# Embedding tower with NOT, AND and OR networks and top MLP

A Trainium2 kernel in raw Bass, and a series of changes to it. Each change is traced through the code, then its result is given.

The kernel gathers embedding rows for 512 samples, turns them feature-major into `x_hi` and `x_lo`, and runs NOT, AND, OR, mixing and top layers over 8 feature tiles of 128. Except in the transposes and the last matmul, every fp32 operand of the tensor engine is split into a float32r high part, made on the scalar engine, and a remainder, made on the vector engine, and the tensor engine adds three products of them in `mm`. Slots 0 and 1 are transposed on the tensor engine through `tp`; slots 2 to 7 are gathered by quarter rows, so that the 32 by 32 blocks of `dve.transpose` finish the turn into `turned_buf`. The sync engine streams weights through `w_raw`, while the pool engine issues the gathers. Counting semaphores such as `w_ready`, `w_used`, `filled`, `turned` and `evacuated` order all engines.

## The inputs

The reference program's inputs, by name, type and shape:

~~~text
dense_ctx: float32 [512, 16]
ids: int32 [512, 8]
tbl_0: float32 [12500, 1024]
tbl_1: float32 [1250, 1024]
tbl_2: float32 [1000, 1024]
tbl_3: float32 [12500, 1024]
tbl_4: float32 [1000, 1024]
tbl_5: float32 [1250, 1024]
tbl_6: float32 [1250, 1024]
tbl_7: float32 [1250, 1024]
W_top1: float32 [1040, 512]
b_top1: float32 [512]
W_top2: float32 [512, 256]
b_top2: float32 [256]
W_top3: float32 [256, 1]
L0_rec_Wn1: float32 [1024, 1024]
L0_rec_bn1: float32 [1024]
L0_rec_Wn2: float32 [1024, 1024]
L0_rec_bn2: float32 [1024]
L0_rec_Wa1: float32 [2048, 1024]
L0_rec_ba1: float32 [1024]
L0_rec_Wa2: float32 [1024, 1024]
L0_rec_ba2: float32 [1024]
L0_rec_Wo1: float32 [2048, 1024]
L0_rec_bo1: float32 [1024]
L0_rec_Wo2: float32 [1024, 1024]
L0_rec_bo2: float32 [1024]
L0_rec_not_idx: int32 [2]
L0_rec_and_pairs: int32 [2, 2]
L0_rec_or_pairs: int32 [1, 2]
~~~

## The kernel

This version passes the check below.

~~~python
from contextlib import ExitStack
import concourse.bass as bass
from concourse import mybir
P = 128
F32 = mybir.dt.float32
F32R = mybir.dt.float32r
I32 = mybir.dt.int32
ALU = mybir.AluOpType
ACT = mybir.ActivationFunctionType
AX = mybir.AxisListType
SCRATCH = 4096
N_NAT = 6
N_RAW = 4
N_SPLIT = 2
KG = 4
N_SLOTS = 8
N_TURNED = 6
Q = 4
R = P // Q
def logic_tower(nc, dense, ids, fields, table, first_row, Wn1, Wn2, Wa1, Wa2, Wo1, Wo2, Wt1, Wt2, bias_rows, out):
    B, NF = ids.shape
    H = Wn1.shape[0]
    ND = dense.shape[1]
    T1, T2 = Wt1.shape[1], Wt2.shape[1]
    BT, KT = B // P, H // P
    M1, M2 = T1 // P, T2 // P
    N_BIAS = bias_rows.shape[0]
    assert B == 512 and KT == 2 * KG and M1 == KG and NF == 8 and ND <= P
    S_NOT1, S_NOT2, S_AND1, S_OR1, S_MIX, S_TOP1 = (n * KT for n in range(6))
    S_TOP2 = S_TOP1 + M1
    S_Y = S_TOP2 + M2
    G_NOT1, G_NOT2, G_AND1 = 0, 2 * KT, 4 * KT
    G_OR1, G_MIX, G_TOP1 = G_AND1 + 4 * KT, G_AND1 + 8 * KT, G_AND1 + 12 * KT
    G_TOP2 = G_TOP1 + 2 * M1
    C_N1, C_N2, C_A1, C_A2, C_O1, C_O2, C_T1 = (n * KT for n in range(7))
    C_T2 = C_T1 + M1
    C_W3 = C_T2 + M2
    assert N_BIAS == C_W3 + M2
    U_REM = N_SLOTS * BT
    U_PAIR = 2 * BT
    X_USES = [sum(u % N_NAT == n for u in range(U_PAIR)) for n in range(N_NAT)]
    with ExitStack() as ctx:
        def sb(name, shape, dt):
            return ctx.enter_context(nc.sbuf_tensor(name, shape, dt))
        def sem(name):
            return ctx.enter_context(nc.semaphore(name))
        x_hi = sb("x_hi", [P, 4, KT, B], F32R)
        x_lo = sb("x_lo", [P, 4, KT, B], F32R)
        tanh_out = sb("tanh_out", [P, 2, KT, B], F32)
        and_hidden = sb("and_hidden", [P, KT, B], F32)
        nat = sb("nat", [P, N_NAT, H], F32)
        w_raw = sb("w_raw", [P, N_RAW, KG, P], F32)
        w_hi = sb("w_hi", [P, N_SPLIT, KG, P], F32R)
        w_lo = sb("w_lo", [P, N_SPLIT, KG, P], F32R)
        ident = sb("ident", [P, P], F32)
        bias = sb("bias", [P, N_BIAS], F32)
        mix_bias = sb("mix_bias", [P, KT], F32)
        rows_i = sb("rows_i", [P, BT, 2], I32)
        quarter_rows = sb("quarter_rows", [P, BT * Q, N_SLOTS - 2], I32)
        field_rows_i = sb("field_rows_i", [P, BT, NF], I32)
        rem_e = sb("rem_e", [P, NF], F32)
        rem_t = sb("rem_t", [P, 2], F32)
        one_by_count = sb("one_by_count", [P, 1], F32)
        flags = sb("flags", [P, 2, N_SLOTS], I32)
        rem_rows = tanh_out[:, 0, :, :].rearrange("p k b -> p (k b)").rearrange("p (t h) -> p t h", t=BT)
        rem_sum = tanh_out[:, 1, :, :].rearrange("p k b -> p (k b)").rearrange("p (t h) -> p t h", t=BT)
        setup = and_hidden[:, :, :].rearrange("p k b -> p (k b)")
        used = [0]
        def scratch(n, dt=F32):
            at, used[0] = used[0], used[0] + n
            v = setup[:, at:at + n]
            return v if dt == F32 else v.bitcast(dt)
        ids_i = scratch(BT * NF, I32).rearrange("p (t f) -> p t f", t=BT)
        ids_f = scratch(BT * NF).rearrange("p (t f) -> p t f", t=BT)
        fields_i = scratch(N_SLOTS, I32)
        fields_f = scratch(N_SLOTS)
        first_i = scratch(NF, I32)
        first_f = scratch(NF)
        field_no_i = scratch(NF, I32)
        field_no = scratch(NF)
        is_field = scratch(N_SLOTS * NF).rearrange("p (s f) -> p s f", s=N_SLOTS)
        picked = scratch(BT * 2 * NF).rearrange("p (t s f) -> p t s f", t=BT, s=2)
        rows_f = scratch(BT * 2).rearrange("p (t s) -> p t s", t=BT)
        quadrant = scratch(1)
        q_ids_i = scratch(BT * Q * NF, I32).rearrange("p (t f) -> p t f", f=NF)
        q_ids_f = scratch(BT * Q * NF).rearrange("p (t f) -> p t f", f=NF)
        q_picked = scratch(BT * Q * (N_SLOTS - 2) * NF).rearrange("p (t s f) -> p t s f", f=NF, s=N_SLOTS - 2)
        q_rows_f = scratch(BT * Q * (N_SLOTS - 2)).rearrange("p (t s) -> p t s", s=N_SLOTS - 2)
        is_not = scratch(3 * N_SLOTS).rearrange("p (a s) -> p a s", a=3)
        paired = scratch(NF)
        remains = scratch(NF)
        no_not = scratch(NF)
        pair_of = scratch(2 * N_SLOTS * NF).rearrange("p (a s f) -> p a s f", a=2, s=N_SLOTS)
        other = scratch(4)
        bias_raw = scratch(P)
        assert used[0] <= KT * B
        dense_nat = nat[:, 4, 0:BT * P].rearrange("p (t d) -> p t d", t=BT)
        dense_w = nat[:, 5, 0:T1]
        TAIL_W, TAIL_X = KT - 2, KT - 1
        top_out = tanh_out[:, 1, 0:M2, :]
        y_row = tanh_out[0:1, 1, M2, :]
        mm = ctx.enter_context(nc.psum_tensor("mm", [P, 2, 2, B], F32))
        tp = ctx.enter_context(nc.psum_tensor("tp", [P, 2, KT, P], F32))
        quarters = table.rearrange("r (i c) -> (r i) c", i=Q)
        def raw_buf(u):
            return u % 2
        def turned_buf(u):
            n = (u - U_PAIR) % N_TURNED
            if n >= N_TURNED - 2:
                return tp[:, n - (N_TURNED - 2), :, :]
            return nat[:, 2 + n, :].rearrange("p (k b) -> p k b", k=KT)
        def by_tile(rows):
            return rows.rearrange("p (c k) -> p k c", k=KT)
        rem_dram = nc.dram_tensor("rem_dram", [P, BT, H], F32, kind="Internal").ap()
        ids_in = sem("ids_in")
        fields_in = sem("fields_in")
        first_in = sem("first_in")
        q_ids_in = sem("q_ids_in")
        bias_in = sem("bias_in")
        dense_in = sem("dense_in")
        dense_w_in = sem("dense_w_in")
        nat_in = [sem(f"nat_in{n}") for n in range(N_NAT)]
        rem_in = [sem(f"rem_in{n}") for n in range(BT)]
        raw_in = [sem(f"raw_in{n}") for n in range(N_RAW)]
        const_made = sem("const_made")
        setup_step = sem("setup_step")
        rows_ready = sem("rows_ready")
        flags_ready = sem("flags_ready")
        bias_turned = sem("bias_turned")
        bias_ready = sem("bias_ready")
        rem_used = sem("rem_used")
        rem_stored = sem("rem_stored")
        rem_back = sem("rem_back")
        tail_zeroed = sem("tail_zeroed")
        tail_turned = sem("tail_turned")
        tail_hi = sem("tail_hi")
        tail_ready = sem("tail_ready")
        w_hi_ready = sem("w_hi_ready")
        w_ready = sem("w_ready")
        w_used = sem("w_used")
        transposed = sem("transposed")
        turned = sem("turned")
        fill_hi = sem("fill_hi")
        filled = sem("filled")
        pair_hi = sem("pair_hi")
        pair_lo = sem("pair_lo")
        act_step = sem("act_step")
        evac_act = sem("evac_act")
        and_hi = sem("and_hi")
        and_ready = sem("and_ready")
        mix_step = sem("mix_step")
        mix_sum = sem("mix_sum")
        evacuated = sem("evacuated")
        y_done = sem("y_done")
        y_ready = sem("y_ready")
        stored = sem("stored")
        block = ctx.enter_context(nc.Block())
        @block.sync
        def _(sp):
            def granule(w, k_tile, m, g, q):
                if not (isinstance(g, int) and g < N_RAW):
                    sp.wait_ge(w_ready, g - N_RAW + 1)
                src = w[k_tile * P:(k_tile + KG) * P, bass.ds(m * P, P)].rearrange("(k p) n -> p k n", p=P)
                sp.dma_start(w_raw[:, q, :, :], src).then_inc(raw_in[q], 16)
            def two_steps(parts, g0, i):
                for n in range(2 * len(parts)):
                    half, part = divmod(n, len(parts))
                    w, k_tile = parts[part]
                    granule(w, k_tile, i * 2 + half, i * (2 * len(parts)) + (g0 + n), (g0 + n) % N_RAW)
            not1 = [(Wn1, 0), (Wn1, KG)]
            two_steps(not1, G_NOT1, 0)
            with sp.Fori(1, KT // 2) as i:
                two_steps(not1, G_NOT1, i)
            with sp.Fori(0, KT // 2) as i:
                two_steps([(Wn2, 0), (Wn2, KG)], G_NOT2, i)
            for n in range(8):
                granule(Wa1, (n // 4 * 2 + n % 2) * KG, n // 2 % 2, G_AND1 + n, (G_AND1 + n) % N_RAW)
            with sp.Fori(1, KT // 2) as i:
                two_steps([(Wa1, n * KG) for n in range(4)], G_AND1, i)
            with sp.Fori(0, KT // 2) as i:
                two_steps([(Wo1, n * KG) for n in range(4)], G_OR1, i)
            with sp.Fori(0, KT // 2) as i:
                two_steps([(Wa2, 0), (Wa2, KG), (Wo2, 0), (Wo2, KG)], G_MIX, i)
            with sp.Fori(0, M1 // 2) as i:
                two_steps([(Wt1, 0), (Wt1, KG)], G_TOP1, i)
            for m in range(M2):
                granule(Wt2, 0, m, G_TOP2 + m, (G_TOP2 + m) % N_RAW)
            sp.wait_ge(y_ready, 1)
            sp.dma_start(out.rearrange("b o -> o b"), y_row).then_inc(stored, 16)
            sp.wait_ge(stored, 16)
        @block.gpsimd
        def _(pool):
            pool.iota(field_no_i, pattern=[[1, NF]], base=0, channel_multiplier=0).then_inc(const_made, 1)
            pool.memset(ident[:, :], 0.0).then_inc(const_made, 1)
            pool.memset(rem_sum, 0.0).then_inc(const_made, 1)
            pool.wait_ge(const_made, 3)
            pool.affine_select(out=ident[:, :], in_=ident[:, :], compare_op=ALU.not_equal, fill=1.0, base=0,
                               pattern=[[-1, P]], channel_multiplier=1).then_inc(const_made, 1)
            def gather(rows, tab, index, signal):
                pool.indirect_dma_start(rows, None, tab,
                                        bass.IndirectOffsetOnAxis(ap=index, axis=0)).then_inc(signal, 16)
            def gather_quarters(u):
                slot, bt = divmod(u, BT)
                if u < U_PAIR + 2:
                    pool.wait_ge(transposed, U_PAIR)
                else:
                    pool.wait_ge(turned, u - U_PAIR - 1)
                for g in range(Q):
                    n = bt * Q + g
                    gather(nat[:, raw_buf(u), g * (H // Q):(g + 1) * (H // Q)], quarters,
                           quarter_rows[:, n, slot - 2:slot - 1], nat_in[raw_buf(u)])
            pool.wait_ge(rows_ready, 1)
            for u in range(U_PAIR):
                slot, bt = divmod(u, BT)
                if u >= N_NAT:
                    pool.wait_ge(transposed, u - N_NAT + 1)
                gather(nat[:, u % N_NAT, :], table, rows_i[:, bt, slot:slot + 1], nat_in[u % N_NAT])
            pool.wait_ge(rows_ready, 3)
            for f in range(NF):
                for bt in range(BT):
                    if f:
                        pool.wait_ge(rem_used, (f - 1) * BT + bt + 1)
                    gather(rem_rows[:, bt, :], table, field_rows_i[:, bt, f:f + 1], rem_in[bt])
                if f == 0:
                    gather_quarters(U_PAIR)
                    gather_quarters(U_PAIR + 1)
            pool.wait_ge(rem_used, NF * BT)
            pool.dma_start(rem_dram, rem_sum).then_inc(rem_stored, 16)
            for u in range(U_PAIR + 2, U_REM):
                gather_quarters(u)
            pool.wait_ge(filled, U_REM)
            pool.wait_ge(rem_stored, 16)
            pool.dma_start(nat[:, 0:BT, :], rem_dram).then_inc(rem_back, 16)
            pool.memset(nat[:, BT:BT + 2, 0:B], 0.0).then_inc(tail_zeroed, 1)
            pool.wait_ge(tail_zeroed, 1)
            pool.dma_start(dense_nat[:, :, 0:ND], dense.rearrange("(t p) d -> p t d", p=P)).then_inc(dense_in, 16)
            pool.dma_start(dense_w[0:ND, :], Wt1[H:H + ND, :]).then_inc(dense_w_in, 16)
        @block.tensor
        def _(pe):
            def transpose_rows(rows, n):
                for k in range(KT):
                    last = pe.transpose(tp[:, n % 2, k, :], by_tile(rows)[:, k, :], ident[:, :])
                last.then_inc(transposed, 1)
            def transpose_not(u):
                pe.wait_ge(nat_in[u % N_NAT], 16 * (u // N_NAT + 1))
                if u >= 2:
                    pe.wait_ge(filled, u - 1)
                transpose_rows(nat[:, u % N_NAT, :], u)
            def transpose_rem(bt):
                pe.wait_ge(rem_back, 16)
                pe.wait_ge(filled, U_REM + max(bt - 1, 0))
                transpose_rows(nat[:, bt, :], bt)
            def products(bank, wh, wl, x, k, first, last):
                for j, buf in enumerate(x):
                    pe.matmul(bank[:, j, :], wh, x_hi[:, buf, k, :], start=first, stop=False)
                    pe.matmul(bank[:, j, :], wh, x_lo[:, buf, k, :], start=False, stop=False)
                for j, buf in enumerate(x):
                    ins = pe.matmul(bank[:, j, :], wl, x_hi[:, buf, k, :], start=False, stop=last)
                return ins
            def step(t, g, parity, operands, before=None, after=None, q0=0, dense_m=None):
                bank = mm[:, parity, :, :]
                pe.wait_ge(evacuated, t - 1) if not (isinstance(t, int) and t < 2) else None
                if dense_m is not None:
                    pe.wait_ge(tail_ready, 2)
                    cols = slice(dense_m * P, (dense_m + 1) * P)
                    products(bank, x_hi[:, 1, TAIL_W, cols], x_lo[:, 1, TAIL_W, cols], (1,), TAIL_X, True, False)
                n = sum(size for _, size in operands)
                tiles = [(x, k) for x, size in operands for k in range(size)]
                for at, (x, k) in enumerate(tiles):
                    if at % KG == 0:
                        pe.wait_ge(w_ready, g + at // KG + 1)
                    if before and at in before:
                        pe.wait_ge(*before[at])
                    q = (q0 + at // KG) % N_SPLIT
                    ins = products(bank, w_hi[:, q, at % KG, :], w_lo[:, q, at % KG, :], x, k,
                                   at == 0 and dense_m is None, at == n - 1)
                    if at % KG == KG - 1:
                        ins.then_inc(w_used, 1)
                    if after and at in after:
                        transpose_rem(after[at])
            def stage(t0, g0, operands, first, last, before=None):
                granules = sum(size for _, size in operands) // KG
                with pe.Fori(first, last) as i:
                    for half in range(2):
                        step(i * 2 + (t0 + half), i * (2 * granules) + (g0 + half * granules), half, operands, before)
            pe.wait_ge(bias_in, 16)
            pe.wait_ge(const_made, 4)
            pe.transpose(mm[:, 0, 0, 0:N_BIAS], bias_raw[0:N_BIAS, :], ident[0:N_BIAS, 0:N_BIAS]).then_inc(bias_turned, 1)
            for u in range(BT):
                transpose_not(u)
            pe.wait_ge(bias_ready, 1)
            for x in range(2):
                pe.wait_ge(filled, (x + 1) * BT)
                for k in range(KT):
                    q, kk = divmod(k, KG)
                    pe.wait_ge(w_ready, q + 1)
                    ins = products(mm[:, 0, x:x + 1, :], w_hi[:, q, kk, :], w_lo[:, q, kk, :], (x,), k,
                                   k == 0, k == KT - 1)
                    if x == 1 and kk == KG - 1:
                        ins.then_inc(w_used, 1)
                    if x == 0 and k % 2 == 0:
                        transpose_not(BT + k // 2)
            nots = [((0, 1), KT)]
            step(1, G_NOT1 + 2, 1, nots)
            stage(S_NOT1, G_NOT1, nots, 1, KT // 2)
            stage(S_NOT2, G_NOT2, [((2, 3), KT)], 0, KT // 2, {KT - 1: (evacuated, S_NOT2)})
            for n in range(4):
                half, parity = divmod(n, 2)
                if half == 0:
                    pe.wait_ge(evacuated, S_AND1 + parity - 1)
                elif parity == 0:
                    pe.wait_ge(filled, U_PAIR + 4 * BT)
                for k in range(KT):
                    g, kk = G_AND1 + 2 * n + k // KG, k % KG
                    pe.wait_ge(w_ready, g + 1) if kk == 0 else None
                    pe.wait_ge(pair_lo, 2 * k + 2) if n == 0 else None
                    ins = products(mm[:, parity, :, :], w_hi[:, g % N_SPLIT, kk, :], w_lo[:, g % N_SPLIT, kk, :],
                                   (2 * half, 2 * half + 1), k, half == 0 and k == 0, half == 1 and k == KT - 1)
                    if kk == KG - 1:
                        ins.then_inc(w_used, 1)
            stage(S_AND1, G_AND1, [((0, 1), KT), ((2, 3), KT)], 1, KT // 2)
            stage(S_OR1, G_OR1, [((0,), KT), ((1,), KT)], 0, KT // 2,
                  {0: (filled, U_REM - BT), KT: (filled, U_REM)})
            mixed = [((2,), KT), ((3,), KT)]
            before = {KT - 1: (and_ready, KT), 2 * KT - 1: (evacuated, S_MIX)}
            step(S_MIX, G_MIX, 0, mixed, before, after={KT + 2 * n: n for n in range(BT)})
            pe.wait_ge(dense_in, 16)
            pe.wait_ge(filled, U_REM + BT - 1)
            for bt in range(BT):
                last = pe.transpose(tp[:, 0, bt, :], dense_nat[:, bt, :], ident[:, :])
            last.then_inc(tail_turned, 1)
            step(S_MIX + 1, G_MIX + 4, 1, mixed, before)
            stage(S_MIX, G_MIX, mixed, 1, KT // 2, before)
            for m in range(M1):
                step(S_TOP1 + m, G_TOP1 + 2 * m, m % 2, [((0,), KT)], {KT - 1: (evacuated, S_TOP1)}, dense_m=m)
            for m in range(M2):
                step(S_TOP2 + m, G_TOP2 + m, m % 2, [((1,), KG)], {KG - 1: (evacuated, S_TOP2)}, q0=m)
            for m in range(M2):
                pe.wait_ge(evac_act, S_TOP2 + m + 1)
                last = pe.matmul(mm[0:1, 0, 0, :], bias[:, C_W3 + m:C_W3 + m + 1], top_out[:, m, :],
                                 start=m == 0, stop=m == M2 - 1)
            last.then_inc(y_done, 1)
        def column(c, m):
            return bias[:, bass.ds(m + c, 1)]
        def tile(t, m):
            return t[:, bass.ds(m, 1), :].rearrange("p k b -> p (k b)")
        @block.scalar
        def _(act):
            act.dma_start(ids_i, ids.rearrange("(t p) f -> p t f", p=P)).then_inc(ids_in, 16)
            act.dma_start(fields_i, fields.partition_broadcast(P)).then_inc(fields_in, 16)
            act.dma_start(first_i, first_row.partition_broadcast(P)).then_inc(first_in, 16)
            act.dma_start(bias_raw[0:N_BIAS, :], bias_rows).then_inc(bias_in, 16)
            for i in range(Q):
                act.dma_start(q_ids_i[i * R:(i + 1) * R, :, :],
                              ids.rearrange("(t r) f -> r t f", r=R)).then_inc(q_ids_in, 16)
            def split(c, i=0, per=0):
                g = i * per + c
                act.wait_ge(raw_in[c % N_RAW], i * (16 * (per // N_RAW)) + 16 * (c // N_RAW + 1))
                if c >= N_SPLIT:
                    act.wait_ge(w_used, g - N_SPLIT + 1)
                act.activation(w_hi[:, c % N_SPLIT, :, :], w_raw[:, c % N_RAW, :, :], ACT.Copy).then_inc(w_hi_ready, 1)
            def fill(u, buf):
                slot, bt = divmod(u, BT)
                to = x_hi[:, buf, :, bt * P:(bt + 1) * P]
                if slot < 2:
                    act.wait_ge(transposed, u + 1)
                    act.activation(to, tp[:, u % 2, :, :], ACT.Copy).then_inc(fill_hi, 1)
                    return
                act.wait_ge(turned, u - U_PAIR + 1)
                if slot < 4:
                    with act.If(is_not_field[slot] == 0):
                        act.activation(to, turned_buf(u), ACT.Copy).then_inc(fill_hi, 1)
                    with act.Else():
                        act.sem_inc(fill_hi, 1)
                    return
                with act.If(is_not_field[slot] == 0):
                    act.activation(to, turned_buf(u), ACT.Copy).then_inc(fill_hi, 1)
                with act.Else():
                    of = tanh_out[:, bass.ds(which_not[slot], 1), :, bt * P:(bt + 1) * P]
                    act.activation(to, of.rearrange("p a k b -> p (a k) b"), ACT.Copy).then_inc(fill_hi, 1)
            def to_hidden(bufs, c):
                def evac(m, t, parity):
                    n = len(bufs)
                    for j in range(n):
                        act.activation(mm[:, parity, j, :], mm[:, parity, j, :], ACT.Relu,
                                       bias=column(c, m)).then_inc(act_step, 1)
                    act.wait_ge(act_step, act_base[c] + m * n + n)
                    for j, buf in enumerate(bufs):
                        last = act.activation(tile(x_hi[:, buf, :, :], m), mm[:, parity, j, :], ACT.Copy)
                    last.then_inc(evac_act, 1)
                return evac
            act_base = {C_N1: 0, C_O1: 2 * KT, C_T1: 3 * KT}
            def not2_evac(m, t, parity):
                act.wait_ge(rem_stored, 16)
                for j in range(2):
                    last = act.activation(tile(tanh_out[:, j, :, :], m), mm[:, parity, j, :], ACT.Tanh,
                                          bias=column(C_N2, m))
                last.then_inc(evac_act, 1)
                act.wait_ge(evac_act, t + 1)
                for buf in range(2):
                    with act.If(is_not_field[2 + buf] == 1):
                        of = tanh_out[:, bass.ds(which_not[2 + buf], 1), m, :]
                        act.activation(x_hi[:, buf, m, :], of.rearrange("p a b -> p (a b)"), ACT.Copy).then_inc(pair_hi, 1)
                    with act.Else():
                        act.sem_inc(pair_hi, 1)
            def and_evac(m, t, parity):
                act.activation(tile(and_hidden, m), mm[:, parity, 0, :], ACT.Relu, bias=column(C_A1, m))
                act.activation(mm[:, parity, 1, :], mm[:, parity, 1, :], ACT.Relu,
                               bias=column(C_A1, m)).then_inc(evac_act, 1)
            def or_evac(m, t, parity):
                act.activation(tile(x_hi[:, 2, :, :], m), tile(and_hidden, m), ACT.Copy).then_inc(and_hi, 1)
                to_hidden((3,), C_O1)(m, t, parity)
            def mix_evac(m, t, parity):
                act.wait_ge(mix_sum, m + 1)
                act.activation(tile(x_hi[:, 0, :, :], m), tile(tanh_out[:, 0, :, :], m), ACT.Copy,
                               scale=one_by_count[:, 0:1]).then_inc(evac_act, 1)
            def step(i, half, t0, g0, granules, evac):
                per = 2 * granules
                c = g0 + half * granules
                for n in range(2, granules + 2):
                    split(c + n, i, per)
                act.wait_ge(w_used, i * per + c + granules)
                evac(i * 2 + half, i * 2 + (t0 + half), half)
            def stage(t0, g0, granules, evac, first=0, last=KT // 2):
                with act.Fori(first, last) as i:
                    for half in range(2):
                        step(i, half, t0, g0, granules, evac)
            split(0)
            split(1)
            for u in range(2 * BT):
                fill(u, u // BT)
            act.wait_ge(bias_ready, 1)
            stage(S_NOT1, G_NOT1, 2, to_hidden((2, 3), C_N1))
            act.wait_ge(flags_ready, 1)
            is_not_field = {s: act.value_load(flags[0:1, 0, s:s + 1], min_val=0, max_val=1) for s in range(2, N_SLOTS)}
            which_not = {s: act.value_load(flags[0:1, 1, s:s + 1], min_val=0, max_val=1) for s in range(2, N_SLOTS)}
            for m in range(KT):
                c = G_NOT2 + 2 * m
                split(c + 2)
                split(c + 3)
                act.wait_ge(w_used, c + 2)
                not2_evac(m, S_NOT2 + m, m % 2)
                for u in range(U_PAIR + 2 * m, U_PAIR + 2 * m + 2) if m < BT else ():
                    fill(u, u // BT - 2)
            fill(16, 2), fill(17, 2), fill(18, 2), fill(19, 2)
            split(G_AND1 + 2)
            fill(20, 3), fill(21, 3)
            split(G_AND1 + 3)
            fill(22, 3), fill(23, 3)
            for n in range(4, 7):
                split(G_AND1 + n)
            act.wait_ge(w_used, G_AND1 + 6)
            and_evac(0, S_AND1, 0)
            for n in range(7, 10):
                split(G_AND1 + n)
            act.wait_ge(w_used, G_AND1 + 8)
            and_evac(1, S_AND1 + 1, 1)
            stage(S_AND1, G_AND1, 4, and_evac, 1, KT // 2 - 1)
            step(KT // 2 - 1, 0, S_AND1, G_AND1, 4, and_evac)
            split(G_OR1 - 2)
            split(G_OR1 - 1)
            act.wait_ge(w_used, G_OR1 - 2)
            for u in range(6 * BT, 7 * BT):
                fill(u, 0)
            split(G_OR1)
            for u in range(7 * BT, 8 * BT):
                fill(u, 1)
            split(G_OR1 + 1)
            act.wait_ge(w_used, G_OR1)
            and_evac(KT - 1, S_OR1 - 1, 1)
            stage(S_OR1, G_OR1, 4, or_evac)
            step(0, 0, S_MIX, G_MIX, 4, mix_evac)
            act.wait_ge(tail_turned, 1)
            act.activation(x_hi[:, 1, TAIL_X, :], tp[:, 0, 0:BT, :].rearrange("p t b -> p (t b)"),
                           ACT.Copy).then_inc(tail_hi, 1)
            act.wait_ge(dense_w_in, 16)
            act.activation(x_hi[:, 1, TAIL_W, :], dense_w, ACT.Copy).then_inc(tail_hi, 1)
            step(0, 1, S_MIX, G_MIX, 4, mix_evac)
            stage(S_MIX, G_MIX, 4, mix_evac, 1)
            for m in range(M1):
                c = G_TOP1 + 2 * m
                split(c + 2)
                split(c + 3)
                act.wait_ge(w_used, c + 2)
                to_hidden((1,), C_T1)(m, S_TOP1 + m, m % 2)
            for m in range(M2):
                act.wait_ge(w_used, G_TOP2 + m + 1)
                act.activation(top_out[:, m, :], mm[:, m, 0, :], ACT.Relu, bias=column(C_T2, m)).then_inc(evac_act, 1)
            act.wait_ge(y_done, 1)
            act.activation(y_row, mm[0:1, 0, 0, :], ACT.Copy).then_inc(y_ready, 1)
        @block.vector
        def _(dve):
            done = [0]
            def link(ins):
                done[0] += 1
                ins.then_inc(setup_step, 1)
                dve.wait_ge(setup_step, done[0])
            dve.wait_ge(fields_in, 16)
            dve.wait_ge(const_made, 3)
            dve.tensor_copy(fields_f, fields_i).then_inc(setup_step, 1)
            dve.tensor_copy(field_no, field_no_i).then_inc(setup_step, 1)
            dve.wait_ge(ids_in, 16)
            dve.wait_ge(first_in, 16)
            dve.tensor_copy(ids_f, ids_i).then_inc(setup_step, 1)
            done[0] = 3
            link(dve.tensor_copy(first_f, first_i))
            dve.tensor_tensor(ids_f, ids_f, first_f.unsqueeze(1).to_broadcast([P, BT, NF]), ALU.add).then_inc(setup_step, 1)
            done[0] = 5
            link(dve.tensor_tensor(is_field, fields_f.unsqueeze(2).to_broadcast([P, N_SLOTS, NF]),
                                   field_no.unsqueeze(1).to_broadcast([P, N_SLOTS, NF]), ALU.is_equal))
            link(dve.tensor_tensor(picked, is_field[:, 0:2, :].unsqueeze(1).to_broadcast([P, BT, 2, NF]),
                                   ids_f.unsqueeze(2).to_broadcast([P, BT, 2, NF]), ALU.mult))
            link(dve.tensor_reduce(rows_f, picked, AX.X, ALU.add))
            dve.tensor_copy(rows_i[:, :, :], rows_f).then_inc(rows_ready, 1)
            dve.tensor_copy(field_rows_i[:, :, :], ids_f).then_inc(rows_ready, 1)
            NS = N_SLOTS - 2
            dve.wait_ge(q_ids_in, 16 * Q)
            for i in range(Q):
                dve.memset(quadrant[i * R:(i + 1) * R, :], float(i)).then_inc(setup_step, 1)
            done[0] += Q
            link(dve.tensor_copy(q_ids_f, q_ids_i))
            link(dve.tensor_tensor(q_ids_f, q_ids_f, first_f.unsqueeze(1).to_broadcast([P, BT * Q, NF]), ALU.add))
            link(dve.tensor_tensor(q_picked, is_field[:, 2:N_SLOTS, :].unsqueeze(1).to_broadcast([P, BT * Q, NS, NF]),
                                   q_ids_f.unsqueeze(2).to_broadcast([P, BT * Q, NS, NF]), ALU.mult))
            link(dve.tensor_reduce(q_rows_f, q_picked, AX.X, ALU.add))
            dve.tensor_scalar(quarter_rows[:, :, :], q_rows_f, float(Q), quadrant[:, 0:1], ALU.mult,
                              ALU.add).then_inc(rows_ready, 1)
            link(dve.tensor_reduce(paired, is_field[:, 2:N_SLOTS, :].rearrange("p s f -> p f s"), AX.X, ALU.max))
            link(dve.tensor_scalar(remains, paired, -1.0, 1.0, ALU.mult, ALU.add))
            link(dve.tensor_reduce(other[:, 0:1], remains, AX.X, ALU.add))
            link(dve.tensor_scalar(other[:, 0:1], other[:, 0:1], float((N_SLOTS - 2) // 2), None, ALU.add))
            dve.reciprocal(one_by_count[:, :], other[:, 0:1]).then_inc(setup_step, 1)
            done[0] += 1
            link(dve.tensor_tensor(no_not, is_field[:, 0, :], is_field[:, 1, :], ALU.max))
            link(dve.tensor_scalar(no_not, no_not, -1.0, 1.0, ALU.mult, ALU.add))
            link(dve.tensor_tensor(rem_e[:, :], remains, no_not, ALU.mult))
            for a in range(2):
                last = dve.tensor_tensor(pair_of[:, a, :, :], is_field,
                                         is_field[:, a, :].unsqueeze(1).to_broadcast([P, N_SLOTS, NF]), ALU.mult)
            link(last)
            link(dve.tensor_reduce(is_not[:, 0:2, :], pair_of, AX.X, ALU.add))
            dve.tensor_tensor(flags[:, 0, :], is_not[:, 0, :], is_not[:, 1, :], ALU.max).then_inc(setup_step, 1)
            done[0] += 1
            link(dve.tensor_scalar(flags[:, 1, :], is_not[:, 0, :], -1.0, 1.0, ALU.mult, ALU.add))
            link(dve.tensor_tensor(pair_of[:, 0, 0:2, :], is_field[:, 0:2, :],
                                   remains.unsqueeze(1).to_broadcast([P, 2, NF]), ALU.mult))
            link(dve.tensor_reduce(rem_t[:, :], pair_of[:, 0, 0:2, :], AX.X, ALU.add))
            link(dve.tensor_scalar(other[:, 1:2], is_not[:, 0, 1:2], -1.0, 1.0, ALU.mult, ALU.add))
            link(dve.tensor_tensor(rem_t[:, 1:2], rem_t[:, 1:2], other[:, 1:2], ALU.mult))
            dve.sem_inc(flags_ready, 1)
            dve.wait_ge(bias_turned, 1)
            link(dve.tensor_copy(bias[:, :], mm[:, 0, 0, 0:N_BIAS]))
            dve.scalar_tensor_tensor(mix_bias[:, :], bias[:, C_A2:C_A2 + KT], 2.0, bias[:, C_O2:C_O2 + KT],
                                     ALU.mult, ALU.add).then_inc(bias_ready, 1)
            def split(c, i=0, per=0):
                dve.wait_ge(w_hi_ready, i * per + c + 1)
                dve.tensor_tensor(w_lo[:, c % N_SPLIT, :, :], w_raw[:, c % N_RAW, :, :],
                                  w_hi[:, c % N_SPLIT, :, :].bitcast(F32), ALU.subtract).then_inc(w_ready, 1)
            def turn(u):
                n = u - U_PAIR
                dve.wait_ge(nat_in[raw_buf(u)], 16 * X_USES[raw_buf(u)] + 16 * Q * (n // 2 + 1))
                if n >= N_TURNED:
                    dve.wait_ge(filled, u - N_TURNED + 1)
                dve.transpose(turned_buf(u).rearrange("p k (g r) -> p g k r", g=Q),
                              nat[:, raw_buf(u), :].rearrange("p (g c k) -> p g k c", g=Q, k=KT)).then_inc(turned, 1)
            def fill(u, buf):
                slot, bt = divmod(u, BT)
                cols = slice(bt * P, (bt + 1) * P)
                to, hi = x_lo[:, buf, :, cols], x_hi[:, buf, :, cols].bitcast(F32)
                dve.wait_ge(fill_hi, u + 1)
                if slot < 2:
                    dve.tensor_tensor(to, tp[:, u % 2, :, :], hi, ALU.subtract).then_inc(filled, 1)
                    return
                if slot < 4:
                    with dve.If(is_not_field[slot] == 0):
                        dve.tensor_tensor(to, turned_buf(u), hi, ALU.subtract).then_inc(filled, 1)
                    with dve.Else():
                        dve.sem_inc(filled, 1)
                    return
                with dve.If(is_not_field[slot] == 0):
                    dve.tensor_tensor(to, turned_buf(u), hi, ALU.subtract).then_inc(filled, 1)
                with dve.Else():
                    of = tanh_out[:, bass.ds(which_not[slot], 1), :, cols].rearrange("p a k b -> p (a k) b")
                    dve.tensor_tensor(to, of, hi, ALU.subtract).then_inc(filled, 1)
            def lo_part(buf, m, src):
                return dve.tensor_tensor(tile(x_lo[:, buf, :, :], m), src,
                                         tile(x_hi[:, buf, :, :], m).bitcast(F32), ALU.subtract)
            def to_hidden(bufs):
                def evac(m, t, parity):
                    dve.wait_ge(evac_act, t + 1)
                    for j, buf in enumerate(bufs):
                        last = lo_part(buf, m, mm[:, parity, j, :])
                    last.then_inc(evacuated, 1)
                return evac
            def not2_evac(m, t, parity):
                dve.wait_ge(evac_act, t + 1)
                dve.sem_inc(evacuated, 1)
                for buf in range(2):
                    dve.wait_ge(pair_hi, 2 * m + buf + 1)
                    with dve.If(is_not_field[2 + buf] == 1):
                        of = tanh_out[:, bass.ds(which_not[2 + buf], 1), m, :]
                        dve.tensor_tensor(x_lo[:, buf, m, :], of.rearrange("p a b -> p (a b)"),
                                          x_hi[:, buf, m, :].bitcast(F32), ALU.subtract).then_inc(pair_lo, 1)
                    with dve.Else():
                        dve.sem_inc(pair_lo, 1)
            def and_evac(m, t, parity):
                dve.wait_ge(evac_act, t + 1)
                dve.tensor_tensor(tile(and_hidden, m), tile(and_hidden, m), mm[:, parity, 1, :],
                                  ALU.add).then_inc(evacuated, 1)
            def or_evac(m, t, parity):
                t0, t1 = tile(tanh_out[:, 0, :, :], m), tile(tanh_out[:, 1, :, :], m)
                dve.tensor_scalar(t0, t0, rem_t[:, 0:1], None, ALU.mult).then_inc(mix_step, 1)
                dve.wait_ge(and_hi, m + 1)
                lo_part(2, m, tile(and_hidden, m)).then_inc(and_ready, 1)
                dve.wait_ge(mix_step, m + 1)
                dve.scalar_tensor_tensor(t0, t1, rem_t[:, 1:2], t0, ALU.mult, ALU.add)
                to_hidden((3,))(m, t, parity)
            def mix_evac(m, t, parity):
                z = tile(tanh_out[:, 0, :, :], m)
                dve.wait_ge(w_used, mix_used(m))
                dve.scalar_tensor_tensor(z, mm[:, parity, 0, :], mix_bias[:, bass.ds(m, 1)], z, ALU.add,
                                         ALU.add).then_inc(mix_sum, 1)
                dve.wait_ge(evac_act, t + 1)
                dve.scalar_tensor_tensor(tile(x_lo[:, 0, :, :], m), z, one_by_count[:, 0:1],
                                         tile(x_hi[:, 0, :, :], m).bitcast(F32), ALU.mult,
                                         ALU.subtract).then_inc(evacuated, 1)
            def mix_used(m):
                return m * 4 + (G_MIX + 4)
            def step(i, half, t0, g0, granules, evac):
                per = 2 * granules
                c = g0 + half * granules
                for n in range(2, granules + 2):
                    split(c + n, i, per)
                evac(i * 2 + half, i * 2 + (t0 + half), half)
            def stage(t0, g0, granules, evac, first=0, last=KT // 2):
                with dve.Fori(first, last) as i:
                    for half in range(2):
                        step(i, half, t0, g0, granules, evac)
            def not1_evac(m, t, parity):
                to_hidden((2, 3))(m, t, parity)
                if not isinstance(m, int) or m:
                    dve.wait_ge(rem_used, m * BT)
                for bt in range(BT):
                    dve.wait_ge(rem_in[bt], m * 16 + 16)
                    dve.scalar_tensor_tensor(rem_sum[:, bt, :], rem_rows[:, bt, :], rem_e[:, bass.ds(m, 1)],
                                             rem_sum[:, bt, :], ALU.mult, ALU.add).then_inc(rem_used, 1)
            split(0)
            split(1)
            for u in range(2 * BT):
                fill(u, u // BT)
            step(0, 0, S_NOT1, G_NOT1, 2, not1_evac)
            step(0, 1, S_NOT1, G_NOT1, 2, not1_evac)
            stage(S_NOT1, G_NOT1, 2, not1_evac, 1)
            is_not_field = {s: dve.value_load(flags[0:1, 0, s:s + 1], min_val=0, max_val=1) for s in range(2, N_SLOTS)}
            which_not = {s: dve.value_load(flags[0:1, 1, s:s + 1], min_val=0, max_val=1) for s in range(2, N_SLOTS)}
            turn_at = [(8, 9), (10, 11), (12, 13), (14, 15), (16, 17), (18, 19), (20,), (21,)]
            for m in range(KT):
                split(G_NOT2 + 2 * m + 2)
                split(G_NOT2 + 2 * m + 3)
                not2_evac(m, S_NOT2 + m, m % 2)
                for u in turn_at[m]:
                    turn(u)
                for u in range(U_PAIR + 2 * m, U_PAIR + 2 * m + 2) if m < BT else ():
                    fill(u, u // BT - 2)
            fill(16, 2), fill(17, 2)
            turn(22)
            fill(18, 2), fill(19, 2)
            split(G_AND1 + 2)
            turn(23)
            fill(20, 3), fill(21, 3)
            split(G_AND1 + 3)
            fill(22, 3), fill(23, 3)
            for n in range(4, 7):
                split(G_AND1 + n)
            and_evac(0, S_AND1, 0)
            for n in range(7, 10):
                split(G_AND1 + n)
            and_evac(1, S_AND1 + 1, 1)
            turn(24)
            for m in range(2, KT - 1):
                step(m // 2, m % 2, S_AND1, G_AND1, 4, and_evac)
                turn(23 + m)
            split(G_OR1 - 2)
            split(G_OR1 - 1)
            fill(24, 0), fill(25, 0)
            turn(30)
            fill(26, 0), fill(27, 0)
            split(G_OR1)
            turn(31)
            for u in range(28, 32):
                fill(u, 1)
            split(G_OR1 + 1)
            and_evac(KT - 1, S_OR1 - 1, 1)
            dve.wait_ge(evacuated, S_OR1)
            stage(S_OR1, G_OR1, 4, or_evac)
            split(G_MIX + 2)
            split(G_MIX + 3)
            dve.wait_ge(evacuated, S_MIX)
            for bt in range(BT):
                part = tanh_out[:, 0, :, bt * P:(bt + 1) * P]
                dve.wait_ge(transposed, U_PAIR + bt + 1)
                dve.tensor_tensor(part, part, tp[:, bt % 2, :, :], ALU.add).then_inc(filled, 1)
            split(G_MIX + 4)
            split(G_MIX + 5)
            dve.wait_ge(filled, U_REM + BT)
            mix_evac(0, S_MIX, 0)
            dve.wait_ge(tail_hi, 1)
            dve.tensor_tensor(x_lo[:, 1, TAIL_X, :], tp[:, 0, 0:BT, :].rearrange("p t b -> p (t b)"),
                              x_hi[:, 1, TAIL_X, :].bitcast(F32), ALU.subtract).then_inc(tail_ready, 1)
            dve.wait_ge(tail_hi, 2)
            dve.tensor_tensor(x_lo[:, 1, TAIL_W, :], dense_w, x_hi[:, 1, TAIL_W, :].bitcast(F32),
                              ALU.subtract).then_inc(tail_ready, 1)
            step(0, 1, S_MIX, G_MIX, 4, mix_evac)
            stage(S_MIX, G_MIX, 4, mix_evac, 1)
            for m in range(M1):
                c = G_TOP1 + 2 * m
                split(c + 2) if c + 2 < G_TOP2 + M2 else None
                split(c + 3) if c + 3 < G_TOP2 + M2 else None
                to_hidden((1,))(m, S_TOP1 + m, m % 2)
def kernel(dense_ctx, ids, tbl_0, tbl_1, tbl_2, tbl_3, tbl_4, tbl_5, tbl_6, tbl_7, W_top1, b_top1, W_top2, b_top2,
           W_top3, L0_rec_Wn1, L0_rec_bn1, L0_rec_Wn2, L0_rec_bn2, L0_rec_Wa1, L0_rec_ba1, L0_rec_Wa2, L0_rec_ba2,
           L0_rec_Wo1, L0_rec_bo1, L0_rec_Wo2, L0_rec_bo2, L0_rec_not_idx, L0_rec_and_pairs, L0_rec_or_pairs):
    import numpy as np
    import concourse.bacc as bacc
    from concourse.bass_utils import run_bass_kernel_spmd
    tables = [tbl_0, tbl_1, tbl_2, tbl_3, tbl_4, tbl_5, tbl_6, tbl_7]
    sizes = [t.shape[0] for t in tables]
    H_TILES = tbl_0.shape[1] // P
    arrays = {
        "dense": dense_ctx,
        "ids": ids,
        "fields": np.concatenate([np.ravel(L0_rec_not_idx), np.ravel(np.transpose(L0_rec_and_pairs)),
                                  np.ravel(L0_rec_or_pairs)]),
        "table": np.concatenate(tables).reshape(-1, H_TILES, P).transpose(0, 2, 1).reshape(-1, H_TILES * P),
        "first_row": np.array([sum(sizes[:n]) for n in range(len(sizes))], np.int32),
        "Wn1": L0_rec_Wn1, "Wn2": L0_rec_Wn2, "Wa1": L0_rec_Wa1, "Wa2": L0_rec_Wa2,
        "Wo1": L0_rec_Wo1, "Wo2": L0_rec_Wo2, "Wt1": W_top1, "Wt2": W_top2,
        "bias_rows": np.concatenate([L0_rec_bn1, L0_rec_bn2, L0_rec_ba1, L0_rec_ba2, L0_rec_bo1, L0_rec_bo2,
                                     b_top1, b_top2, np.ravel(W_top3)]).reshape(-1, P),
    }
    arrays = {k: np.ascontiguousarray(v) for k, v in arrays.items()}
    nc = bacc.Bacc("TRN2", target_bir_lowering=False, num_devices=1, dynamic_dma_scratch_size=SCRATCH)
    aps = {k: nc.dram_tensor(k, v.shape, mybir.dt.from_np(v.dtype), kind="ExternalInput").ap()
           for k, v in arrays.items()}
    out = nc.dram_tensor("out", (ids.shape[0], 1), F32, kind="ExternalOutput").ap()
    logic_tower(nc, *aps.values(), out)
    return run_bass_kernel_spmd(nc, [arrays], core_ids=[0]).results[0]["out"]
~~~

## The check

Each version is built for the chip and then run in the instruction-level simulator with its race detector on. The run must end, and the outputs must be finite and agree with the reference within bounds. A version can fail by a data race (a PSUM bank conflict among them), a semaphore race, a deadlock, NaN or inf, wrong values, a read of memory that it has not written, or a refusal by the build. The simulator fills memory that was never written with NaN and refuses most reads of bytes that still belong to an earlier tile.

## Change 1, to the kernel above

~~~diff
--- before.py
+++ after.py
@@ -61,6 +61,8 @@
         rem_e = sb("rem_e", [P, NF], F32)
         rem_t = sb("rem_t", [P, 2], F32)
         one_by_count = sb("one_by_count", [P, 1], F32)
+        idle_act = sb("idle_act", [P, (U_REM - U_PAIR) // 3 + 2 * KT], F32)
+        idle_dve = sb("idle_dve", [P, (U_REM - U_PAIR) // 3 + 2 * KT], F32)
         flags = sb("flags", [P, 2, N_SLOTS], I32)
         rem_rows = tanh_out[:, 0, :, :].rearrange("p k b -> p (k b)").rearrange("p (t h) -> p t h", t=BT)
         rem_sum = tanh_out[:, 1, :, :].rearrange("p k b -> p (k b)").rearrange("p (t h) -> p t h", t=BT)
@@ -359,6 +361,10 @@
                 if c >= N_SPLIT:
                     act.wait_ge(w_used, g - N_SPLIT + 1)
                 act.activation(w_hi[:, c % N_SPLIT, :, :], w_raw[:, c % N_RAW, :, :], ACT.Copy).then_inc(w_hi_ready, 1)
+            idle = iter(range(idle_act.shape[1]))
+            def nothing(signal):
+                n = next(idle)
+                act.activation(idle_act[:, n:n + 1], ident[:, 0:1], ACT.Copy).then_inc(signal, 1)
             def fill(u, buf):
                 slot, bt = divmod(u, BT)
                 to = x_hi[:, buf, :, bt * P:(bt + 1) * P]
@@ -371,7 +377,7 @@
                     with act.If(is_not_field[slot] == 0):
                         act.activation(to, turned_buf(u), ACT.Copy).then_inc(fill_hi, 1)
                     with act.Else():
-                        act.sem_inc(fill_hi, 1)
+                        nothing(fill_hi)
                     return
                 with act.If(is_not_field[slot] == 0):
                     act.activation(to, turned_buf(u), ACT.Copy).then_inc(fill_hi, 1)
@@ -402,7 +408,7 @@
                         of = tanh_out[:, bass.ds(which_not[2 + buf], 1), m, :]
                         act.activation(x_hi[:, buf, m, :], of.rearrange("p a b -> p (a b)"), ACT.Copy).then_inc(pair_hi, 1)
                     with act.Else():
-                        act.sem_inc(pair_hi, 1)
+                        nothing(pair_hi)
             def and_evac(m, t, parity):
                 act.activation(tile(and_hidden, m), mm[:, parity, 0, :], ACT.Relu, bias=column(C_A1, m))
                 act.activation(mm[:, parity, 1, :], mm[:, parity, 1, :], ACT.Relu,
@@ -563,6 +569,10 @@
                     dve.wait_ge(filled, u - N_TURNED + 1)
                 dve.transpose(turned_buf(u).rearrange("p k (g r) -> p g k r", g=Q),
                               nat[:, raw_buf(u), :].rearrange("p (g c k) -> p g k c", g=Q, k=KT)).then_inc(turned, 1)
+            idle = iter(range(idle_dve.shape[1]))
+            def nothing(signal):
+                n = next(idle)
+                dve.memset(idle_dve[:, n:n + 1], 0.0).then_inc(signal, 1)
             def fill(u, buf):
                 slot, bt = divmod(u, BT)
                 cols = slice(bt * P, (bt + 1) * P)
~~~

In the `Else` branches of `fill` and `not2_evac` on the scalar engine, `act.sem_inc` becomes a one-column copy from `ident` into `idle_act`; the vector engine gains a `nothing` that is not yet called. Two things are to be checked: whether every read of `ident` by `nothing` is ordered after the `affine_select` that finishes it, and whether `idle_act` has a separate column for each call of `nothing`.

`pool.affine_select` finishes `ident` and carries the fourth increment of `const_made`. It is issued behind `pool.wait_ge(const_made, 3)`, so a count of 4 exists only once it has completed. The tensor engine passes `pe.wait_ge(const_made, 4)` before its first transpose, and each `transpose_rows` adds one to `transposed`. The scalar engine first runs `fill` for `u` from 0 to 7, each behind `act.wait_ge(transposed, u + 1)`, and meets `nothing` only afterwards, in the loop over `m` that calls `not2_evac`. Every read of `ident[:, 0:1]` therefore follows the finished write, and the transposes that share `ident` only read it.

`idle_act` has (32 - 8) // 3 + 2 * 8 = 24 columns. `fill` calls `nothing` for slots 2 and 3 over 4 batch tiles, 8 times; `not2_evac` calls it for 2 buffers in each of 8 trips of a Python loop, 16 times. `next(idle)` is drawn while the kernel is built, so the 24 calls take columns 0 to 23 once each. Either branch still adds exactly one to `fill_hi` or `pair_hi`.

Verdict: it passes the check.

Result: the version passed the check.

## Change 2, to the kernel above

~~~diff
--- before.py
+++ after.py
@@ -109,8 +109,8 @@
             if n >= N_TURNED - 2:
                 return tp[:, n - (N_TURNED - 2), :, :]
             return nat[:, 2 + n, :].rearrange("p (k b) -> p k b", k=KT)
-        def by_tile(rows):
-            return rows.rearrange("p (c k) -> p k c", k=KT)
+        def by_quarter(rows):
+            return rows.rearrange("p (i k c) -> p k i c", i=Q, k=KT)
         rem_dram = nc.dram_tensor("rem_dram", [P, BT, H], F32, kind="Internal").ap()
         ids_in = sem("ids_in")
         fields_in = sem("fields_in")
@@ -196,6 +196,8 @@
             pool.wait_ge(const_made, 3)
             pool.affine_select(out=ident[:, :], in_=ident[:, :], compare_op=ALU.not_equal, fill=1.0, base=0,
                                pattern=[[-1, P]], channel_multiplier=1).then_inc(const_made, 1)
+            for i in range(Q):
+                pool.memset(quadrant[i * R:(i + 1) * R, :], float(i)).then_inc(const_made, 1)
             def gather(rows, tab, index, signal):
                 pool.indirect_dma_start(rows, None, tab,
                                         bass.IndirectOffsetOnAxis(ap=index, axis=0)).then_inc(signal, 16)
@@ -239,7 +241,7 @@
         def _(pe):
             def transpose_rows(rows, n):
                 for k in range(KT):
-                    last = pe.transpose(tp[:, n % 2, k, :], by_tile(rows)[:, k, :], ident[:, :])
+                    last = pe.transpose(tp[:, n % 2, k, :], by_quarter(rows)[:, k, :, :], ident[:, :])
                 last.then_inc(transposed, 1)
             def transpose_not(u):
                 pe.wait_ge(nat_in[u % N_NAT], 16 * (u // N_NAT + 1))
@@ -515,9 +517,7 @@
             dve.tensor_copy(field_rows_i[:, :, :], ids_f).then_inc(rows_ready, 1)
             NS = N_SLOTS - 2
             dve.wait_ge(q_ids_in, 16 * Q)
-            for i in range(Q):
-                dve.memset(quadrant[i * R:(i + 1) * R, :], float(i)).then_inc(setup_step, 1)
-            done[0] += Q
+            dve.wait_ge(const_made, 4 + Q)
             link(dve.tensor_copy(q_ids_f, q_ids_i))
             link(dve.tensor_tensor(q_ids_f, q_ids_f, first_f.unsqueeze(1).to_broadcast([P, BT * Q, NF]), ALU.add))
             link(dve.tensor_tensor(q_picked, is_field[:, 2:N_SLOTS, :].unsqueeze(1).to_broadcast([P, BT * Q, NS, NF]),
@@ -562,7 +562,7 @@
                 if n >= N_TURNED:
                     dve.wait_ge(filled, u - N_TURNED + 1)
                 dve.transpose(turned_buf(u).rearrange("p k (g r) -> p g k r", g=Q),
-                              nat[:, raw_buf(u), :].rearrange("p (g c k) -> p g k c", g=Q, k=KT)).then_inc(turned, 1)
+                              nat[:, raw_buf(u), :].rearrange("p (g k c) -> p g k c", g=Q, k=KT)).then_inc(turned, 1)
             def fill(u, buf):
                 slot, bt = divmod(u, BT)
                 cols = slice(bt * P, (bt + 1) * P)
@@ -731,7 +731,7 @@
         "ids": ids,
         "fields": np.concatenate([np.ravel(L0_rec_not_idx), np.ravel(np.transpose(L0_rec_and_pairs)),
                                   np.ravel(L0_rec_or_pairs)]),
-        "table": np.concatenate(tables).reshape(-1, H_TILES, P).transpose(0, 2, 1).reshape(-1, H_TILES * P),
+        "table": np.concatenate(tables).reshape(-1, H_TILES, Q, R).transpose(0, 2, 1, 3).reshape(-1, H_TILES * P),
         "first_row": np.array([sum(sizes[:n]) for n in range(len(sizes))], np.int32),
         "Wn1": L0_rec_Wn1, "Wn2": L0_rec_Wn2, "Wa1": L0_rec_Wa1, "Wa2": L0_rec_Wa2,
         "Wo1": L0_rec_Wo1, "Wo2": L0_rec_Wo2, "Wt1": W_top1, "Wt2": W_top2,
~~~

The columns of `table` are reordered by quarter, `by_quarter` and `turn` read that order, and the `quadrant` memsets move to the pool engine under `const_made`. Two things are to be checked: whether `const_made` at 4 and at `4 + Q` guarantees finished writes of `ident` and `quadrant`, and whether `by_quarter` and `turn` both read features in the order in which `table` stores them.

`iota`, two memsets, `affine_select` and four `quadrant` memsets give `const_made` eight increments, so `dve.wait_ge(const_made, 4 + Q)` stands behind all of them. `pe.wait_ge(const_made, 4)` needs one of the last five, and those five are issued with no wait between them. The Trainium skill's GPSIMD page says that consecutive Pool instructions do not hold the Q7 cores together. Whether the wait for 4 still covers `affine_select` is a question for the simulator's run, which comes after the build.

The host now puts feature `k*128 + i*32 + c` at column `i*256 + k*32 + c`. `"p (i k c) -> p k i c"` and `"p (g k c) -> p g k c"` both address that order. But `by_quarter(rows)[:, k, :, :]` leaves two free dimensions: 4 runs at a step of 256, each of 32 columns at a step of 1. Since 32 differs from 256, they cannot merge.

The skill's TensorE page gives a transpose as `in.T @ identity`, so this view is the stationary operand, which must be partitions by columns under a single step. `transpose_not(0)` meets this while instructions are being built, before any simulation.

Verdict: the build refuses it.

Result: the version was refused by the build.

~~~text
AssertionError: matmul: the stationary operand (lhsT) lowers to [[6144, 128], [256, 4], [1, 32]], which must be a [K, M] pattern with exactly one free dimension (got 3 dims including the partition dim); slice or rearrange lhsT so its free dims merge (the compiler back end: "RHS AP can only have one free dimension")
  line 240, in logic_tower: @block.tensor
  line 292, in _: transpose_not(u)
  line 250, in transpose_not: transpose_rows(nat[:, u % N_NAT, :], u)
  line 244, in transpose_rows: last = pe.transpose(tp[:, n % 2, k, :], by_quarter(rows)[:, k, :, :], ident[:, :])
~~~

## Change 3, to the kernel above

~~~diff
--- before.py
+++ after.py
@@ -731,7 +731,7 @@
         "ids": ids,
         "fields": np.concatenate([np.ravel(L0_rec_not_idx), np.ravel(np.transpose(L0_rec_and_pairs)),
                                   np.ravel(L0_rec_or_pairs)]),
-        "table": np.concatenate(tables).reshape(-1, H_TILES, P).transpose(0, 2, 1).reshape(-1, H_TILES * P),
+        "table": np.concatenate(tables).reshape(-1, H_TILES, Q, R).transpose(0, 2, 1, 3).reshape(-1, H_TILES * P),
         "first_row": np.array([sum(sizes[:n]) for n in range(len(sizes))], np.int32),
         "Wn1": L0_rec_Wn1, "Wn2": L0_rec_Wn2, "Wa1": L0_rec_Wa1, "Wa2": L0_rec_Wa2,
         "Wo1": L0_rec_Wo1, "Wo2": L0_rec_Wo2, "Wt1": W_top1, "Wt2": W_top2,
~~~

The host now stores each row of `table` by quarter, then feature tile, then column within the quarter, and the device code stays as it is. Two things are to be checked: whether `by_tile` still selects the 128 features of tile `k` in order from a gathered row, and whether the pattern `(g c k)` in `turn` matches the order inside each gathered quarter.

The new host order puts feature `k*128 + i*32 + r` at column `i*256 + k*32 + r`. `by_tile` splits a row as `(c k)` with `k=KT`, so tile `k`, partition `c` reads column `c*8 + k`. For tile 0, partition 1 that is column 8, which now holds feature 8 in place of 1. For tile 1, partition 0 it is column 1, which holds feature 1 in place of 128. The transposes of slots 0 and 1 and of the remaining rows therefore deliver permuted features.

Inside a gathered quarter of 256 columns the new order is `k*32 + c`, while `turn` reads `(g c k)`, column `c*8 + k`. Slots 2 to 7 get the same permutation: tile 1, column 0 of a quarter reads position 1, which belongs to tile 0.

`granule` loads weights by `"(k p) n -> p k n"`, so partition `p` of tile `k` carries weight row `k*128 + p`. `Wn1` thus multiplies features that belong to other rows, and so do `Wa1`, `Wo1` and `Wt1` wherever their inputs come from gathered rows. All shapes, byte counts and semaphore counts are unchanged, so the kernel ends with finite but wrong outputs.

Verdict: it gives wrong values.

Result: the version gave wrong values.

~~~text
output 0 (512, 1): relative error 8.774e-01 (under 2e-2 is asked for); farthest at (178, 0): 0.36864373087882996 for 0.002942930907011032
~~~

## Change 4, to the kernel above

~~~diff
--- before.py
+++ after.py
@@ -562,7 +562,7 @@
                 if n >= N_TURNED:
                     dve.wait_ge(filled, u - N_TURNED + 1)
                 dve.transpose(turned_buf(u).rearrange("p k (g r) -> p g k r", g=Q),
-                              nat[:, raw_buf(u), :].rearrange("p (g c k) -> p g k c", g=Q, k=KT)).then_inc(turned, 1)
+                              nat[:, raw_buf(u), :].rearrange("p (g k c) -> p g k c", g=Q, k=KT)).then_inc(turned, 1)
             def fill(u, buf):
                 slot, bt = divmod(u, BT)
                 cols = slice(bt * P, (bt + 1) * P)
~~~

The source pattern of `dve.transpose` in `turn` changes from `(g c k)` to `(g k c)`, with `table` and `by_tile` left as they are. Two things are to be checked: whether the new pattern matches the column order of the quarters that `gather_quarters` brings into `nat`, and whether `turned_buf(u)` holds in each tile `k` the features that `fill` must place in `x_hi` and `x_lo`.

The host's `.transpose(0, 2, 1)` stores feature `k*128 + c` at column `c*8 + k` of a row. `quarters` cuts the row into 4 pieces of 256 columns, and `gather_quarters` copies a piece unchanged, so a quarter in `nat` holds 32 groups of 8, tile index fastest. The new pattern `"p (g k c) -> p g k c"` reads tile `k`, column `c` at position `k*32 + c`. That position holds column `(k*32 + c) // 8` of tile `c % 8`.

For tile 1, column 0 of the first quarter the position is 32, which holds column 4 of tile 0. `turned_buf(u)` then offers feature 4 where feature 128 belongs, and the scalar and vector `fill` carry it into tile 1 of `x_hi` and `x_lo`. `granule` pairs that partition with weight row 128 of `Wa1` or `Wo1`, or with row 1152 for slots 4, 5 and 7, whose weights start 8 tiles later.

`by_tile` still agrees with the host, so slots 0 and 1 and the remaining rows stay right. A slot from 2 to 7 is spared only where its field is one of the two NOT fields and `tanh_out` replaces it. Shapes and counts are unchanged; the AND and OR inputs are finite but permuted.

Verdict: it gives wrong values.

Result: the version gave wrong values.

~~~text
output 0 (512, 1): relative error 6.540e-01 (under 2e-2 is asked for); farthest at (99, 0): 0.363547146320343 for 0.02800736576318741
~~~

## Change 5, on top of change 1

~~~diff
--- before.py
+++ after.py
@@ -585,7 +585,7 @@
                     with dve.If(is_not_field[slot] == 0):
                         dve.tensor_tensor(to, turned_buf(u), hi, ALU.subtract).then_inc(filled, 1)
                     with dve.Else():
-                        dve.sem_inc(filled, 1)
+                        nothing(filled)
                     return
                 with dve.If(is_not_field[slot] == 0):
                     dve.tensor_tensor(to, turned_buf(u), hi, ALU.subtract).then_inc(filled, 1)
@@ -612,7 +612,7 @@
                         dve.tensor_tensor(x_lo[:, buf, m, :], of.rearrange("p a b -> p (a b)"),
                                           x_hi[:, buf, m, :].bitcast(F32), ALU.subtract).then_inc(pair_lo, 1)
                     with dve.Else():
-                        dve.sem_inc(pair_lo, 1)
+                        nothing(pair_lo)
             def and_evac(m, t, parity):
                 dve.wait_ge(evac_act, t + 1)
                 dve.tensor_tensor(tile(and_hidden, m), tile(and_hidden, m), mm[:, parity, 1, :],
~~~

In the `Else` branches of `fill` and `not2_evac` on the vector engine, `dve.sem_inc` becomes a one-column memset of `idle_dve` that increments the semaphore. Two things are to be checked: whether `filled` and `pair_lo` rise by exactly one in either branch and only after the earlier `x_lo` writes they stand for, and whether `idle_dve` has a separate column for each call of `nothing`.

`fill` writes `x_lo` for slots 2 and 3 when `is_not_field[slot] == 0`, and `not2_evac` when it is 1; the other branch now runs one memset carrying one increment. `filled` thus gains one per `u` and `pair_lo` two per `m`. The Trainium skill's PSUM page says that the vector queue is strict FIFO and that an increment attached to an engine instruction fires on its completion, so each memset counts behind the `x_lo` writes issued before it.

At `m` = 0 `pair_lo` reaches 2 before fills 8 to 15 are issued. The tensor engine also waits there for `w_ready` at `G_AND1 + 1`, given by `split(G_AND1)`, which the vector engine issues at `m` = 7, behind all those fills. The second half waits for `filled` at `U_PAIR + 4 * BT` = 24, all fills through 23.

`idle_dve` has 8 + 16 = 24 columns. `fill` calls `nothing` for 2 slots by 4 batch tiles, and `not2_evac` for 2 buffers in 8 unrolled trips. The 24 draws of `next(idle)` give each memset its own column.

Verdict: it passes the check.

Result: the version passed the check.
